# A change to a kernel

A Trainium2 kernel in raw Bass. Each change is traced through the code before it is run; then its result is given, and at the end why.

## The inputs

From the reference program:

~~~python
kernel_name = 'mk_flamingo_gated_d2_seqx_r4_393e32'
~~~

The reference program's inputs, by name, type and shape:

~~~text
x: float32 [2, 512, 256]
ctx_1024: float32 [2, 1024, 256]
mask_BxS2_ff1: float32 [2, 1024]
mask_BxS2_ik0: int32 [2, 1024]
g_xattn: float32 [2]
g_ffn: float32 [2]
L0_xattn_cos: float32 [1024, 32]
L0_xattn_sin: float32 [1024, 32]
L0_xattn_ln_lat_g: float32 [256]
L0_xattn_ln_lat_b: float32 [256]
L0_xattn_ln_ctx_g: float32 [256]
L0_xattn_ln_ctx_b: float32 [256]
L0_xattn_Wq: float32 [256, 1024]
L0_xattn_Wkv: float32 [256, 2048]
L0_xattn_Wo: float32 [1024, 256]
L0_xattn_bo: float32 [256]
L0_ffn_clip_x: float32 [1]
L0_ffn_clip_down: float32 [1]
L0_ffn_w_gate: float32 [704, 256]
L0_ffn_w_up: float32 [704, 256]
L0_ffn_w_down: float32 [256, 704]
L1_xattn_Wq: float32 [256, 256]
L1_xattn_bq: float32 [256]
L1_xattn_Wk: float32 [256, 256]
L1_xattn_bk: float32 [256]
L1_xattn_Wv: float32 [256, 256]
L1_xattn_bv: float32 [256]
L1_xattn_Wo: float32 [256, 256]
L1_xattn_bo: float32 [256]
L1_ffn_kernel: float32 [256, 256]
L1_ffn_bias: float32 [256]
L1_ffn_a: float32 [256, 16]
L1_ffn_b: float32 [16, 256]
~~~

## The kernel

This version passes the check below. Parts that the changes do not touch are left out, as marked.

~~~python
from contextlib import ExitStack
import concourse.bass as bass
from concourse import mybir
F32 = mybir.dt.float32
F32R = mybir.dt.float32r
BF16 = mybir.dt.bfloat16
I32 = mybir.dt.int32
ALU = mybir.AluOpType
ACT = mybir.ActivationFunctionType
AX = mybir.AxisListType
ABSMAX = bass.bass_isa.ReduceOp.absmax
P = 128
D = 256
KC = D // P
NB = 2
S = 512
SK = 1024
QT = S // P
KT = SK // P
NT = NB * QT
CT = NB * KT
TOK = NB * S
CTOK = NB * SK
H0 = 16
DH0 = 64
INNER = H0 * DH0
PAIRS = H0 // 2
# ... lines 28 to 30 left out
FF = 704
FT = -(-FF // P)
# ... lines 33 to 40 left out
def f32(ap):
    return ap.bitcast(F32)
class Steps:
    def __init__(self, engine, semaphore):
        self.engine, self.semaphore, self.count = engine, semaphore, 0
# ... lines 46 to 58 left out
def allocate(nc, ctx, tag):
    def sb(name, shape, dt=F32):
        return ctx.enter_context(nc.sbuf_tensor(f"{tag}_{name}", shape, dt))
    def ps(name, shape, dt=F32):
        return ctx.enter_context(nc.psum_tensor(f"{tag}_{name}", shape, dt))
    def sem(name):
        return ctx.enter_context(nc.semaphore(f"{tag}_{name}"))
# ... lines 66 to 68 left out
        last = steps.step(dve.bn_stats(stats[:, t, :], x[:, t, :]))
    steps.done(last)
    for t in range(tiles):
        last = steps.step(dve.bn_aggr(mv[:, t, :], stats[:, t, :]))
# ... lines 73 to 77 left out
        last = steps.step(dve.tensor_scalar(y[:, t, :], x[:, t, :], mv[:, t, 0:1], rstd[:, t:t + 1],
                                            ALU.subtract, ALU.mult))
    steps.done(last)
def prepare(nc, A, K):
    with ExitStack() as ctx:
        sb, ps, sem = allocate(nc, ctx, "prep")
# ... lines 84 to 89 left out
        w_rows = sb("w_rows", [P, 2, KC, D])
# ... lines 91 to 98 left out
        values = sb("values", [P, 3, S])
# ... lines 100 to 106 left out
        tr = [ps(f"tr{i}", [P, S]) for i in range(4)]
# ... lines 108 to 111 left out
        s_rows = sem("rows")
        s_tr, s_evac, s_split = sem("tr"), sem("evac"), sem("split")
# ... lines 114 to 117 left out
        chunks = ([("cos", h) for h in range(2)] + [("sin", h) for h in range(2)]
                  + [("w", m) for m in range(2)]
                  + [("raw", (k, c)) for k in range(KC) for c in range(CT // 4)]
                  + [("ctx", (k, c)) for k in range(KC) for c in range(CT // 4)]
                  + [("lat", (k, c)) for k in range(KC) for c in range(NT // 4)])
# ... lines 123 to 131 left out
        block = ctx.enter_context(nc.Block())
# ... lines 133 to 157 left out
        def _(act):
# ... lines 159 to 178 left out
            for c, (kind, index) in enumerate(chunks):
# ... lines 180 to 190 left out
                else:
# ... lines 192 to 194 left out
                    act.activation(destination(kind, index)[0], tr[c % 4][:, :], ACT.Identity,
                                   bias=ln_b[:, i, k:k + 1], scale=ln_g[:, i, k:k + 1]).then_inc(s_evac, 1)
# ... lines 197 to 204 left out
        @block.gpsimd
        def _(pool):
            pool.memset(K["ident"][:, :], 0.0).then_inc(s_ident0, 1)
            pool.memset(K["ones"][:, :], 1.0)
            pool.wait_ge(s_ident0, 1)
            pool.affine_select(out=K["ident"][:, :], in_=K["ident"][:, :], compare_op=ALU.not_equal, fill=1.0,
                               base=0, pattern=[[-1, P]], channel_multiplier=1).then_inc(s_ident, 1)
        @block.vector
        def _(dve):
            steps = Steps(dve, s_dve)
            dve.wait_ge(s_load["rot"], 32)
# ... lines 216 to 222 stand in the diff
            layer_norm_statistics(dve, None, steps, ctx_rows, CT, stats, mv, rstd, s_var, s_std)
            dve.wait_ge(s_std, 1)
            layer_norm_rows(dve, steps, ctx_rows, ctx_norm, CT, mv, rstd)
            dve.sem_inc(s_rows, 1)
            dve.wait_ge(s_load["x"], 32)
            for n, (src, dst) in enumerate(((K["x"], x_norm), (x_norm, x_norm))):
                layer_norm_statistics(dve, None, steps, src, NT, stats, mv, rstd, s_var, s_std)
                dve.wait_ge(s_std, n + 2)
                layer_norm_rows(dve, steps, src, dst, NT, mv, rstd)
            dve.sem_inc(s_rows, 1)
            dve.wait_ge(s_load["mask"], 32)
            steps.step(dve.tensor_scalar(bias[:, :], verse[:, :], 0.0, VERSE_BIAS, ALU.is_gt, ALU.mult))
# ... lines 235 to 238 left out
            dve.tensor_tensor(bias_lo, bias[:, :], f32(bias_hi), ALU.subtract).then_inc(s_bias, 1)
            for c, (kind, index) in enumerate(chunks):
                if kind not in split_kinds:
                    continue
                slot, hi, lo = destination(kind, index)
                dve.wait_ge(s_evac, c + 1)
                steps.link(dve.tensor_copy(hi, slot))
                dve.tensor_tensor(lo, slot, f32(hi), ALU.subtract).then_inc(s_split, 1)
# ... lines 247 to 255 left out
            for j in range(CT // 2):
                dve.wait_ge(s_vmm, j + 1)
                for i in range(2):
                    last = dve.tensor_tensor(K["v1"][:, 2 * j + i, :], tr[2 + j % 2][:, i * D:(i + 1) * D],
# ... lines 260 to 262 left out
        def _(pe):
            pe.wait_ge(s_ident, 1)
            for c, (kind, index) in enumerate(chunks):
# ... lines 266 to 273 left out
                for i in range(4):
                    if kind in ("cos", "sin"):
                        src = rot_quad[:, 0 if kind == "cos" else 1, 4 * index + i].rearrange("p q d -> p (q d)")
                    elif kind == "w":
                        src = w_rows[:, index, i % 2, (i // 2) * P:(i // 2 + 1) * P]
                    else:
                        k, g = index
                        rows = {"raw": ctx_rows, "ctx": ctx_norm, "lat": x_norm}[kind]
                        src = rows[:, 4 * g + i, k * P:(k + 1) * P]
# ... lines 283 to 302 left out
def attend_rotary(nc, A, K):
    with ExitStack() as ctx:
        sb, ps, sem = allocate(nc, ctx, "rot")
        w_rows = sb("w_rows", [P, KC, 3, P])
        w_hi = sb("w_hi", [P, KC, 2, P], F32R)
        w_lo = sb("w_lo", [P, KC, 2, P], F32R)
        w_v = sb("w_v", [P, KC, P])
        keys = [[sb(f"keys{b}{h}", [P, SK], F32R) for h in range(2)] for b in range(2)]
        q_hi = [[sb(f"q_hi{b}{h}", [P, S], F32R) for h in range(2)] for b in range(2)]
        q_lo = [[sb(f"q_lo{b}{h}", [P, S], F32R) for h in range(2)] for b in range(2)]
        values = [sb(f"values{b}", [P, KT, P]) for b in range(2)]
# ... lines 314 to 319 stand in the diff
        k_hi = sb("k_hi", [P, SK], F32R)
        k_lo = sb("k_lo", [P, SK], F32R)
# ... lines 322 to 352 stand in the diff
                cols = bass.ts(pair, P)
# ... lines 354 to 360 stand in the diff
                    for src, dst in ((qs_hi, q_hi), (qs_lo, q_lo)):
# ... lines 362 to 389 stand in the diff
        def _(pe):
# ... lines 391 to 413 stand in the diff
                        at = b * SK + ((chunk - 3) * 4 + t) * P
                        for k in range(KC):
                            mm = pe.matmul(out[:, t * P:(t + 1) * P], K["ctxT"][:, k, at:at + P], w_v[:, k, :],
                                           start=k == 0, stop=k == KC - 1)
                mm.then_inc(s_proj, 1)
            def score(n, b, kt):
                u = KT * n + kt
                pe.wait_ge(s_exp, u + 1)
                for h in range(2):
                    k_tile = keys[b][h][:, kt * P:(kt + 1) * P]
                    out = scores[kt % 2][:, h * S:(h + 1) * S]
                    pe.matmul(out, k_tile, q_hi[b][h][:, :], start=True, stop=False)
                    mm = pe.matmul(out, k_tile, q_lo[b][h][:, :], start=False, stop=True)
# ... lines 427 to 578 stand in the diff
                    u = KT * n + kt
# ... lines 580 to 670 stand in the diff
            for t in range(NT):
                dve.wait_ge(s_mm, t + 1)
                if t >= 2:
                    dve.wait_ge(s_out, t - 1)
                dve.tensor_tensor(part[:, t % 2, :], mm_ps[t % 2][:, :], bo[:, :], ALU.add).then_inc(s_part, 1)
                dve.wait_ge(s_part, t + 1)
                dve.scalar_tensor_tensor(out=K["x"][:, t, :], in0=part[:, t % 2, :], scalar=K["gates"][:, 0:1],
                                         in1=K["x"][:, t, :], op0=ALU.mult, op1=ALU.add).then_inc(s_out, 1)
def feed_quantised(nc, A, K):
    with ExitStack() as ctx:
        sb, ps, sem = allocate(nc, ctx, "ffq")
        w_rows = [sb("gate_rows", [P, FT, D]), sb("up_rows", [P, FT, D]), sb("down_rows", [P, KC, FF])]
# ... lines 683 to 705 left out
        part = sb("part", [P, 2, D])
        tr = [ps(f"tr{i}", [P, 2 * S], BF16) for i in range(2)]
        gu = [[ps(f"gu{i}{j}", [P, S]) for j in range(2)] for i in range(2)]
        mm_ps = [ps(f"mm{i}", [P, D]) for i in range(2)]
        s_w = [sem(f"w{i}") for i in range(3)]
        s_dve, s_var, s_std = sem("dve"), sem("var"), sem("std")
        s_wint, s_xint, s_hint = sem("wint"), sem("xint"), sem("hint")
        s_tr, s_evac, s_diag, s_bcast = sem("tr"), sem("evac"), sem("diag"), sem("bcast")
# ... lines 714 to 716 left out
        s_mm, s_part, s_out, s_zero = sem("mm"), sem("part"), sem("out"), sem("zero")
# ... lines 718 to 721 left out
        chunks = w_chunks + x_chunks
        def rows_of(t):
            return P if t < FT - 1 else FLAST
        block = ctx.enter_context(nc.Block())
        @block.sync
        def _(sp):
            for i, w in enumerate((A["w_gate"], A["w_up"])):
                sp.dma_start(w_rows[i][:, 0:FT - 1, :], w[0:(FT - 1) * P, :].rearrange("(t p) d -> p t d", p=P)) \
                    .then_inc(s_w[i], 16)
                sp.dma_start(w_rows[i][0:FLAST, FT - 1, :], w[(FT - 1) * P:FF, :]).then_inc(s_w[i], 16)
            sp.dma_start(w_rows[2][:, :, :], A["w_down"].rearrange("(o p) i -> p o i", p=P)).then_inc(s_w[2], 16)
        @block.gpsimd
        def _(pool):
            for i, part in enumerate((w_rows[0][FLAST:P, FT - 1, :], w_rows[1][FLAST:P, FT - 1, :],
                                      hidden[FLAST:P, FT - 1, :], h_max[:, :, :], w_int[2][:, :, FF:FT * P])):
                pool.memset(part, 0.0).then_inc(s_zero, 1)
                pool.wait_ge(s_zero, i + 1)
            for n, dst in enumerate((XMAX, HMAX)):
                pool.wait_ge(s_amax, n + 1)
                pool.partition_all_reduce(small[:, dst:dst + 1], small[:, 8 + n:9 + n], P, ABSMAX).then_inc(s_all, 1)
# ... lines 742 to 778 left out
            steps.link(dve.tensor_copy(ident_bf[:, :], K["ident"][:, :]))
# ... lines 780 to 795 left out
                dve.tensor_scalar(diag[:, o, :], K["ident"][:, :], w_scale[:, 2, o:o + 1], None, ALU.mult) \
# ... lines 797 to 904 left out
        sb, ps, sem = allocate(nc, ctx, "q2")
        x_norm = sb("x_norm", [P, NT, D])
        x_t = sb("x_t", [P, KC, TOK])
        w_rows = sb("w_rows", [P, KC, D])
# ... lines 909 to 916 left out
        tr = [ps(f"tr{i}", [P, S]) for i in range(4)]
        mm_ps = [ps(f"mm{i}", [P, S]) for i in range(2)]
        s_w, s_dve, s_var, s_std, s_rows = sem("w"), sem("dve"), sem("var"), sem("std"), sem("rows")
        s_tr, s_evac, s_mm, s_q, s_split, s_out = sem("tr"), sem("evac"), sem("mm"), sem("q"), sem("split"), sem("out")
        chunks = [("w", 0)] + [("x", (k, b)) for b in range(NB) for k in range(KC)]
        block = ctx.enter_context(nc.Block())
        @block.sync
        def _(sp):
            sp.dma_start(w_rows[:, :, :], A["wq1"].rearrange("(o p) i -> p o i", p=P)).then_inc(s_w, 16)
            sp.dma_start(bq[:, :], A["bq1"].rearrange("(k p) -> p k", p=P), allow_slow_non_contiguous=True).then_inc(s_w, 16)
            for j in range(KC * NB):
                b, o = j // KC, j % KC
                sp.wait_ge(s_split, j + 1)
                for part, dram in ((q_hi, K["queries_hi"]), (q_lo, K["queries_lo"])):
                    sp.dma_start(dram[o * P:(o + 1) * P, b * S:(b + 1) * S], f32(part[:, j, :])).then_inc(s_out, 16)
            sp.wait_ge(s_out, 32 * KC * NB)
# ... lines 933 to 959 left out
        def _(act):
            act.wait_ge(s_var, 1)
            act.activation(rstd[:, :], rstd[:, :], ACT.Sqrt).then_inc(s_std, 1)
            for c, (kind, index) in enumerate(chunks):
                act.wait_ge(s_tr, c + 1)
                if kind == "w":
                    dst = w_t[:, :, :].rearrange("p k o -> p (k o)")
                else:
                    k, b = index
                    dst = x_t[:, k, b * S:(b + 1) * S]
                act.activation(dst, tr[c % 4][:, :], ACT.Copy).then_inc(s_evac, 1)
# ... lines 971 to 988 left out
def attend_masked(nc, A, K):
    SMALL = 96
    HALVES = 2 * QT * 4
    AHEAD = 4
    with ExitStack() as ctx:
        sb, ps, sem = allocate(nc, ctx, "msk")
        keys = [sb(f"keys{b}", [P, 4, SK], F32R) for b in range(2)]
        queries = [sb(f"queries{b}", [P, 4, S], F32R) for b in range(2)]
        max_queries = [sb(f"max_queries{b}", [SMALL, 4, S], F32R) for b in range(2)]
        values = [sb(f"values{b}", [P, KT, 4, 2, DH1]) for b in range(2)]
        probs = [sb(f"probs{i}", [P, 2 * S]) for i in range(4)]
# ... lines 1000 to 1003 left out
        out_t = sb("out_t", [P, S])
        rden = sb("rden", [P, QT, 4])
        scores = [ps(f"scores{i}", [P, 2 * S]) for i in range(2)]
        half_ps = [ps(f"half{i}", [P, S]) for i in range(2)]
        acc = ps("acc", [P, S])
        aux = ps("aux", [P, S])
# ... lines 1010 to 1014 left out
            sem("half"), sem("red"), sem("max"), sem("neg_hi"), sem("neg"), sem("turn_max"), sem("neg_t"),
            sem("negdma"))
        s_scores, s_exp, s_av, s_values = sem("scores"), sem("exp"), sem("av"), sem("values")
        s_out_t, s_turned, s_rden, s_norm = sem("out_t"), sem("turned"), sem("rden"), sem("norm")
        parts = (("keys_hi", "queries_hi"), ("keys_hi", "queries_lo"), ("keys_lo", "queries_hi"),
                 ("keys_lo", "queries_lo"))
        block = ctx.enter_context(nc.Block())
# ... lines 1022 to 1087 left out
            def attend(n, b, kt):
                pe.wait_ge(s_exp, 16 * n + 2 * kt + 2 + 2)
                for h in range(4):
                    mm = pe.matmul(acc[32 * h:32 * h + 32, :],
                                   values[b][:, kt, h, :, :].rearrange("p a d -> p (a d)"),
                                   probs[(2 * kt + h // 2) % 4][:, (h % 2) * S:(h % 2 + 1) * S],
                                   start=kt == 0, stop=kt == KT - 1)
                mm.then_inc(s_av, 1)
# ... lines 1096 to 1182 left out
            def section(quad, b, more):
                n = 2 * quad + b
                if more:
                    stage_values(quad + b, 1 - b, 8 * n + 2)
# ... lines 1187 to 1211 left out
            def normalise(n, quad, b):
                dve.wait_ge(s_turned, n + 2)
                dve.wait_ge(s_norm, n + 1)
                turned = aux[:, :].rearrange("p (t h c) -> p t h c", t=QT, h=4)
                dve.reciprocal(rden[:, :, :], turned[:, :, :, DH1]).then_inc(s_rden, 1)
                dve.wait_ge(s_rden, n + 1)
                for qt in range(QT):
                    last = dve.tensor_tensor(
                        K["attn_rows"][:, b * QT + qt, :].rearrange("p (g h d) -> p g h d", h=4, d=DH1)[:, quad],
                        turned[:, qt, :, 0:DH1], rden[:, qt, :].unsqueeze(2).to_broadcast([P, 4, DH1]), ALU.mult)
                last.then_inc(s_norm, 1)
            def section(quad, b, more):
                n = 2 * quad + b
                if more:
                    for j in range(HALVES):
                        reduce_half(n + 1, j)
                    negate_max(n + 1)
                normalise(n, quad, b)
            each_section(dve, section)
def finish(nc, A, K):
    with ExitStack() as ctx:
        sb, ps, sem = allocate(nc, ctx, "fin")
        w_rows = sb("w_rows", [P, KC, D])
        w_t = sb("w_t", [P, KC, D])
        rows_t = sb("rows_t", [P, KC, TOK])
        bo = sb("bo", [P, D])
# ... lines 1238 to 1242 left out
        part = sb("part", [P, 2, D])
# ... lines 1244 to 1250 left out
        tr = [ps(f"tr{i}", [P, S]) for i in range(4)]
        mm_ps = [ps(f"mm{i}", [P, D]) for i in range(2)]
        low = [ps(f"low{i}", [RANK, S]) for i in range(2)]
        s_w, s_kern, s_load, s_dve, s_var, s_std, s_rows = (
            sem("w"), sem("kern"), sem("load"), sem("dve"), sem("var"), sem("std"), sem("rows"))
        s_tr, s_evac, s_mm, s_part, s_out = sem("tr"), sem("evac"), sem("mm"), sem("part"), sem("out")
        s_low, s_low_t, s_amax, s_all, s_wint, s_store = (
            sem("low"), sem("low_t"), sem("amax"), sem("all"), sem("wint"), sem("store"))
        chunks = [("w", (0, 0))] + [("attn", (k, b)) for b in range(NB) for k in range(KC)] \
            + [("x", (k, b)) for b in range(NB) for k in range(KC)]
        block = ctx.enter_context(nc.Block())
        @block.sync
        def _(sp):
            sp.dma_start(w_rows[:, :, :], A["wo1"].rearrange("(o p) i -> p o i", p=P)).then_inc(s_w, 16)
            sp.dma_start(kern[:, :, :], A["kern"].rearrange("(k p) n -> p k n", p=P)).then_inc(s_kern, 16)
            sp.dma_start(bo[:, :], A["bo1"].partition_broadcast(P)).then_inc(s_load, 16)
            sp.dma_start(ff_bias[:, :], A["ff_bias"].partition_broadcast(P)).then_inc(s_load, 16)
            sp.dma_start(lora_a[:, :, :], A["lora_a"].rearrange("(k p) n -> p k n", p=P)).then_inc(s_load, 16)
            sp.dma_start(lora_b[:, :], A["lora_b"]).then_inc(s_load, 16)
            for t in range(NT):
                sp.wait_ge(s_out, NT + t + 1)
                sp.dma_start(A["out"][t // QT, (t % QT) * P:(t % QT + 1) * P, :], y[:, t, :]).then_inc(s_store, 16)
            sp.wait_ge(s_store, 16 * NT)
        @block.gpsimd
        def _(pool):
            pool.wait_ge(s_amax, 1)
            pool.partition_all_reduce(small[:, 1:2], small[:, 0:1], P, ABSMAX).then_inc(s_all, 1)
        @block.tensor
        def _(pe):
            def turn(c):
                kind, (k, b) = chunks[c]
                if c >= 4:
                    pe.wait_ge(s_evac, c - 3)
                for i in range(4):
                    if kind == "w":
                        src = w_rows[:, i % 2, (i // 2) * P:(i // 2 + 1) * P]
                    else:
                        src = (K["attn_rows"] if kind == "attn" else x_norm)[:, b * QT + i, k * P:(k + 1) * P]
                    mm = pe.transpose(tr[c % 4][:, i * P:(i + 1) * P], src, K["ident"][:, :])
                mm.then_inc(s_tr, 1)
# ... lines 1291 to 1321 left out
        def _(act):
            def evacuate(c):
                kind, (k, b) = chunks[c]
                act.wait_ge(s_tr, c + 1)
                if kind == "w":
                    dst = w_t[:, :, :].rearrange("p k o -> p (k o)")
                else:
                    dst = (rows_t if kind == "attn" else x_t)[:, k, b * S:(b + 1) * S]
# ... lines 1330 to 1340 left out
        def _(dve):
# ... lines 1342 to 1352 left out
            dve.sem_inc(s_wint, 1)
            dve.wait_ge(s_load, 64)
            def residual(t, bias, gate, dst):
                j = t if gate == 1 else NT + t
                dve.wait_ge(s_mm, j + 1)
                if j >= 2:
                    dve.wait_ge(s_out, j - 1)
                dve.tensor_tensor(part[:, t % 2, :], mm_ps[t % 2][:, :], bias[:, :], ALU.add).then_inc(s_part, 1)
                dve.wait_ge(s_part, j + 1)
                dve.scalar_tensor_tensor(out=dst[:, t, :], in0=part[:, t % 2, :], scalar=K["gates"][:, gate:gate + 1],
                                         in1=K["x"][:, t, :], op0=ALU.mult, op1=ALU.add).then_inc(s_out, 1)
            for t in range(NT):
                residual(t, bo, 1, K["x"])
            dve.wait_ge(s_out, NT)
# ... lines 1367 to 1369 left out
            dve.sem_inc(s_rows, 1)
            for t in range(NT):
                residual(t, ff_bias, 3, y)
def gated_cross_attention(nc, A):
    with ExitStack() as ctx:
        K = {}
        for name, shape, dt in (("x", [P, NT, D], F32), ("gates", [P, 4], F32), ("clips", [P, 2], F32),
# ... lines 1377 to 1383 stand in the diff
                                    ("latT_hi", [P, KC, TOK], F32R), ("latT_lo", [P, KC, TOK], F32R),
                                    ("cosT", [P, SK], F32), ("sinT", [P, SK], F32)):
                K[name] = first.enter_context(nc.sbuf_tensor(f"first_{name}", shape, dt))
            prepare(nc, A, K)
# ... lines 1388 to 1391 left out
        with nc.sbuf_tensor("kept_attn_rows", [P, NT, D], F32) as attn_rows:
# ... lines 1393 to 1419 left out
~~~

## The check

Each version is built for the chip and then run in the instruction-level simulator with its race detector on. The run must end, and the outputs must be finite and agree with the reference within bounds. A version can fail by a data race, a semaphore race, a deadlock, NaN or inf, wrong values, a read of memory that it has not written, or a refusal by the build. The simulator fills memory that was never written with NaN and refuses most reads of bytes that still belong to an earlier tile.

## Change 1, to the kernel above

~~~diff
--- before.py
+++ after.py
@@ -216,7 +216,7 @@
             for q in range(4):
                 steps.step(dve.tensor_copy(rot_quad[:, 0, :, q, :], rot_rows[:, 0]))
                 last = steps.step(dve.tensor_scalar(rot_quad[:, 1, :, q, :], rot_rows[:, 1],
-                                                    1.0 if q % 2 == 0 else -1.0, None, ALU.mult))
+                                                    -1.0 if q % 2 == 0 else 1.0, None, ALU.mult))
             steps.done(last)
             dve.sem_inc(s_rows, 1)
             dve.wait_ge(s_load["ctx"], 32)
@@ -314,6 +314,7 @@
         probs = [sb(f"probs{i}", [P, 2 * S]) for i in range(4)]
         sum_first = sb("sum_first", [P, 2 * S])
         sum_last = sb("sum_last", [P, 2 * S])
+        swapped = sb("swapped", [P, 2, S])
         rot_a = sb("rot_a", [P, S])
         rot_b = sb("rot_b", [P, S])
         rot_k = sb("rot_k", [P, 2, S])
@@ -322,31 +323,36 @@
         qs_hi = sb("qs_hi", [P, S], F32R)
         qs_lo = sb("qs_lo", [P, S], F32R)
         out_t = sb("out_t", [P, S])
-        rden = sb("rden", [P, QT * 2])
-        out_rows = [sb(f"out_rows{b}", [P, QT, P]) for b in range(2)]
+        rden = sb("rden", [P, S])
+        out_n = [sb(f"out_n{b}", [P, S]) for b in range(2)]
         scores = [ps(f"scores{i}", [P, 2 * S]) for i in range(2)]
         proj = [ps(f"proj{i}", [P, S]) for i in range(2)]
         acc = ps("acc", [P, S])
-        aux = ps("aux", [P, S])
-        s_w, s_wsplit = sem("w"), sem("wsplit")
+        den = ps("den", [P, S])
+        s_w, s_wsplit_hi, s_wsplit = sem("w"), sem("wsplit_hi"), sem("wsplit")
         s_proj = sem("proj")
-        s_qhi, s_rotk, s_khi = sem("qhi"), sem("rotk"), sem("khi")
-        s_proj_dve, s_proj_act = sem("proj_dve"), sem("proj_act")
-        s_rot = sem("rot")
-        s_qs, s_ks = sem("qs"), sem("ks")
-        s_qdma, s_kdma = sem("qdma"), sem("kdma")
+        s_swap, s_turn_a, s_turn, s_rotk, s_khi = sem("swap"), sem("turn_a"), sem("turn"), sem("rotk"), sem("khi")
+        s_qhi, s_qs, s_ks = sem("qhi"), sem("qs"), sem("ks")
+        s_values = sem("values")
+        s_qdma, s_kdma = sem("qdma"), [sem(f"kdma{c}") for c in range(2)]
         s_scores, s_exp, s_clip = sem("scores"), sem("exp"), sem("clip")
         s_sum_first, s_sum_last, s_av = sem("sum_first"), sem("sum_last"), sem("av")
-        s_out_t, s_den, s_rden, s_turned, s_norm = sem("out_t"), sem("den"), sem("rden"), sem("turned"), sem("norm")
+        s_out_t, s_den, s_rden, s_norm = sem("out_t"), sem("den"), sem("rden"), sem("norm")
         s_store = [sem(f"store{b}") for b in range(NB)]
-        s_wsplit_hi = sem("wsplit_hi")
+        SUMS = 5
         block = ctx.enter_context(nc.Block())
         def each_section(engine, section):
-            with engine.Fori(0, PAIRS - 1) as pair:
+            for b in range(NB):
+                section(0, b, True)
+            with engine.Fori(1, PAIRS - 1) as pair:
                 for b in range(NB):
                     section(pair, b, True)
             for b in range(NB):
                 section(PAIRS - 1, b, b == 0)
+        def is_first(pair, b):
+            return isinstance(pair, int) and pair == 0 and b == 0
+        def is_last_pair(pair):
+            return isinstance(pair, int) and pair == PAIRS - 1
         @block.sync
         def _(sp):
             def load_weights(pair):
@@ -354,7 +360,7 @@
                 for m, w in enumerate((A["wq"], A["wkv"][:, 0:INNER], A["wkv"][:, INNER:2 * INNER])):
                     sp.dma_start(w_rows[:, :, m, :], w.rearrange("(k p) n -> p k n", p=P)[:, :, cols]) \
                         .then_inc(s_w, 16)
-            def spread(n, parity):
+            def spread_queries(n, parity):
                 sp.wait_ge(s_qs, n + 1)
                 for h in range(2):
                     rows = slice(h * DH0, (h + 1) * DH0)
@@ -362,28 +368,38 @@
                         for half in range(2):
                             sp.dma_start(f32(dst[parity][h][half * DH0:(half + 1) * DH0, :]), f32(src[rows, :])) \
                                 .then_inc(s_qdma, 16)
-                sp.wait_ge(s_ks, 2 * n + 2)
+            def spread_keys(n, parity, c):
+                pos = slice(c * S, (c + 1) * S)
+                sp.wait_ge(s_ks, 2 * n + c + 1)
                 for h in range(2):
                     rows = slice(h * DH0, (h + 1) * DH0)
                     for half, src in enumerate((k_hi, k_lo)):
-                        sp.dma_start(f32(keys[parity][h][half * DH0:(half + 1) * DH0, :]), f32(src[rows, :])) \
-                            .then_inc(s_kdma, 16)
+                        sp.dma_start(f32(keys[parity][h][half * DH0:(half + 1) * DH0, pos]), f32(src[rows, pos])) \
+                            .then_inc(s_kdma[c], 16)
+            def store_output(n, pair, b):
+                sp.wait_ge(s_norm, n + 2)
+                sp.dma_start(K["attended_t"][bass.ts(pair, P), b * S:(b + 1) * S], out_n[b][:, :]) \
+                    .then_inc(s_store[b], 16)
             for b in range(NB):
                 sp.sem_inc(s_store[b], 16)
             load_weights(0)
-            spread(0, 0)
+            spread_queries(0, 0)
+            for c in range(2):
+                spread_keys(0, 0, c)
             def section(pair, b, more):
                 n = 2 * pair + b
-                if more and b == 0:
+                if b == 0 and not is_last_pair(pair):
                     sp.wait_ge(s_wsplit, pair + 1)
-                    if not isinstance(pair, int):
-                        load_weights(pair + 1)
+                    load_weights(pair + 1)
                 if more:
-                    spread(n + 1, 1 - b)
-                sp.wait_ge(s_norm, n + 2)
-                sp.dma_start(K["attended"].rearrange("(t p) c -> p t c", p=P)[:, b * QT:(b + 1) * QT, bass.ts(pair, P)],
-                             out_rows[b][:, :, :]).then_inc(s_store[b], 16)
+                    spread_queries(n + 1, 1 - b)
+                if not is_first(pair, b):
+                    store_output(n - 1, pair - 1 + b, 1 - b)
+                if more:
+                    for c in range(2):
+                        spread_keys(n + 1, 1 - b, c)
             each_section(sp, section)
+            store_output(2 * PAIRS - 1, PAIRS - 1, 1)
             for b in range(NB):
                 sp.wait_ge(s_store[b], 16 * PAIRS + 16)
         @block.tensor
@@ -391,23 +407,17 @@
             def project(n, b, chunk):
                 out = proj[(b + chunk) % 2]
                 if chunk < 2:
-                    pe.wait_ge(s_proj_act, 2 * n + 1 + chunk)
+                    pe.wait_ge(s_values, 2 * n + 1 + chunk)
                 elif chunk == 2:
                     pe.wait_ge(s_qs, n + 1)
                 else:
-                    pe.wait_ge(s_proj_dve, 2 * n + chunk - 2)
-                if chunk == 0:
-                    passes = [(w, x, k) for w, x in ((w_hi, K["latT_hi"]), (w_hi, K["latT_lo"]), (w_lo, K["latT_hi"]))
-                              for k in range(KC)]
+                    pe.wait_ge(s_turn_a, 2 * n + chunk - 2)
+                if chunk < 3:
+                    at = b * S if chunk == 0 else b * SK + (chunk - 1) * S
+                    x_hi, x_lo = (K["latT_hi"], K["latT_lo"]) if chunk == 0 else (K["ctxT_hi"], K["ctxT_lo"])
+                    passes = [(w, x, k) for w, x in ((w_hi, x_hi), (w_hi, x_lo), (w_lo, x_hi)) for k in range(KC)]
                     for i, (w, x, k) in enumerate(passes):
-                        mm = pe.matmul(out[:, :], w[:, k, 0, :], x[:, k, b * S:(b + 1) * S],
-                                       start=i == 0, stop=i == len(passes) - 1)
-                elif chunk < 3:
-                    at = b * SK + (chunk - 1) * S
-                    passes = [(w, x, k) for w, x in ((w_hi, K["ctxT_hi"]), (w_hi, K["ctxT_lo"]), (w_lo, K["ctxT_hi"]))
-                              for k in range(KC)]
-                    for i, (w, x, k) in enumerate(passes):
-                        mm = pe.matmul(out[:, :], w[:, k, 1, :], x[:, k, at:at + S],
+                        mm = pe.matmul(out[:, :], w[:, k, min(chunk, 1), :], x[:, k, at:at + S],
                                        start=i == 0, stop=i == len(passes) - 1)
                 else:
                     for t in range(4):
@@ -427,152 +437,168 @@
                 mm.then_inc(s_scores, 1)
             def attend(n, b, kt):
                 pe.wait_ge(s_clip, KT * n + kt + 1)
+                if kt == 0:
+                    pe.wait_ge(s_values, 2 * n + 4)
+                    pe.wait_ge(s_out_t, n + 1)
                 for h in range(2):
                     rows = slice(h * DH0, (h + 1) * DH0)
                     mm = pe.matmul(acc[rows, :], values[b][:, kt, rows], probs[kt % 4][:, h * S:(h + 1) * S],
                                    start=kt == 0, stop=kt == KT - 1)
                 mm.then_inc(s_av, 1)
-            pe.sem_inc(s_turned, 1)
+            def denominators(n):
+                pe.wait_ge(s_norm, n + 1)
+                for i, part in enumerate((sum_first, sum_last)):
+                    pe.wait_ge((s_sum_first, s_sum_last)[i], (SUMS * (n + 2), n + 2)[i])
+                    for h in range(2):
+                        mm = pe.matmul(den[h * DH0:(h + 1) * DH0, :], K["ones"][:, 0:DH0], part[:, h * S:(h + 1) * S],
+                                       start=i == 0, stop=i == 1)
+                mm.then_inc(s_den, 1)
             pe.sem_inc(s_den, 1)
             pe.wait_ge(s_wsplit, 1)
             for chunk in range(5):
                 project(0, 0, chunk)
             def section(pair, b, more):
                 n = 2 * pair + b
-                at_step = {0: (0,), 1: (1,), 3: (2,), 4: (3,)}
                 pe.wait_ge(s_qdma, 16 * 8 * (n + 1))
-                pe.wait_ge(s_kdma, 16 * 4 * (n + 1))
-                pe.wait_ge(s_proj_act, 2 * n + 4)
-                pe.wait_ge(s_out_t, n + 1)
                 for kt in range(KT):
+                    if kt % 4 == 0:
+                        pe.wait_ge(s_kdma[kt // 4], 16 * 4 * (n + 1))
                     score(n, b, kt)
-                    if more:
-                        if kt == 0 and b == 1:
+                    if more and 2 <= kt < 7:
+                        if kt == 2 and b == 1:
                             pe.wait_ge(s_wsplit, pair + 2)
-                        for chunk in at_step.get(kt, ()):
-                            project(n + 1, 1 - b, chunk)
+                        project(n + 1, 1 - b, kt - 2)
                     if kt >= 2:
                         attend(n, b, kt - 2)
-                attend(n, b, KT - 2)
-                attend(n, b, KT - 1)
-                if more:
-                    project(n + 1, 1 - b, 4)
-                pe.wait_ge(s_sum_first, 3 * n + 3)
-                pe.wait_ge(s_sum_last, 3 * n + 6)
-                pe.wait_ge(s_norm, n + 1)
-                for qt in range(QT):
-                    for h in range(2):
-                        at = h * S + qt * P
-                        for i, part in enumerate((sum_first, sum_last)):
-                            mm = pe.matmul(aux[:, qt * 2 + h:qt * 2 + h + 1], part[:, at:at + P], K["ones"][:, 0:1],
-                                           start=i == 0, stop=i == 1)
-                mm.then_inc(s_den, 1)
-                pe.wait_ge(s_rden, n + 1)
-                pe.wait_ge(s_out_t, n + 2)
-                for qt in range(QT):
-                    mm = pe.transpose(aux[:, qt * P:(qt + 1) * P], out_t[:, qt * P:(qt + 1) * P], K["ident"][:, :])
-                mm.then_inc(s_turned, 1)
+                    elif not is_first(pair, b):
+                        attend(n - 1, 1 - b, KT - 2 + kt)
+                        if kt == 1:
+                            denominators(n - 1)
             each_section(pe, section)
+            for kt in (KT - 2, KT - 1):
+                attend(2 * PAIRS - 1, 1, kt)
+            denominators(2 * PAIRS - 1)
         @block.scalar
         def _(act):
             act.sem_inc(s_exp, 2)
-            act.sem_inc(s_proj_act, 2)
+            act.sem_inc(s_values, 2)
             act.sem_inc(s_out_t, 1)
             def queries_hi(n, b, first=False):
                 act.wait_ge(s_proj, 5 * n + 1)
                 if not first:
                     act.wait_ge(s_qdma, 16 * 8 * n)
                 act.activation(qs_hi[:, :], proj[b][:, :], ACT.Copy).then_inc(s_qhi, 1)
+            def swap_keys(n, b, c, first=False):
+                act.wait_ge(s_proj, 5 * n + 2 + c)
+                if not first:
+                    act.wait_ge(s_turn, 2 * n + c - 1)
+                for q in range(4):
+                    src, dst = slice(32 * (q ^ 1), 32 * (q ^ 1) + 32), slice(32 * q, 32 * q + 32)
+                    last = act.activation(swapped[dst, c, :], proj[(b + 1 + c) % 2][src, :], ACT.Copy)
+                last.then_inc(s_swap, 1)
             def values_out(n, b, c):
                 act.wait_ge(s_proj, 5 * n + 4 + c)
                 act.activation(values[b][:, 4 * c:4 * c + 4, :].rearrange("p t d -> p (t d)"),
-                               proj[(b + 3 + c) % 2][:, :], ACT.Copy).then_inc(s_proj_act, 1)
+                               proj[(b + 3 + c) % 2][:, :], ACT.Copy).then_inc(s_values, 1)
+            def output_out(n):
+                act.wait_ge(s_av, KT * n + KT + 4)
+                act.wait_ge(s_norm, n + 1)
+                act.activation(out_t[:, :], acc[:, :], ACT.Copy).then_inc(s_out_t, 1)
             queries_hi(0, 0, first=True)
-            values_out(0, 0, 0)
-            values_out(0, 0, 1)
+            for c in range(2):
+                swap_keys(0, 0, c, first=True)
+            for c in range(2):
+                values_out(0, 0, c)
             def section(pair, b, more):
                 n = 2 * pair + b
                 for kt in range(KT):
                     u = KT * n + kt
                     act.wait_ge(s_scores, u + 1)
                     act.wait_ge(s_av, u + 1)
-                    if kt >= 4:
-                        act.wait_ge(s_sum_first, 3 * n + (1, 1, 2, 3)[kt - 4])
+                    if kt in (2, 3):
+                        act.wait_ge(s_sum_last, n + 1)
                     else:
-                        act.wait_ge(s_sum_last, 3 * n + (1, 1, 2, 3)[kt])
+                        act.wait_ge(s_sum_first, SUMS * n + {0: 4, 1: 5, 4: 6, 5: 6, 6: 7, 7: 8}[kt])
                     act.activation(probs[kt % 4][:, :], scores[kt % 2][:, :], ACT.Exp, scale=DH0 ** -0.5) \
                         .then_inc(s_exp, 1)
-                    if more and kt == 0:
-                        queries_hi(n + 1, 1 - b)
-                    if more and kt == 5:
-                        values_out(n + 1, 1 - b, 0)
-                act.wait_ge(s_av, KT * n + KT + 4)
-                act.wait_ge(s_turned, n + 1)
-                act.activation(out_t[:, :], acc[:, :], ACT.Copy).then_inc(s_out_t, 1)
-                if more:
-                    values_out(n + 1, 1 - b, 1)
+                    if kt == 1 and not is_first(pair, b):
+                        output_out(n - 1)
+                    if more:
+                        if kt == 2:
+                            queries_hi(n + 1, 1 - b)
+                        elif kt in (3, 4):
+                            swap_keys(n + 1, 1 - b, kt - 3)
+                        elif kt in (5, 6):
+                            values_out(n + 1, 1 - b, kt - 5)
             each_section(act, section)
+            output_out(2 * PAIRS - 1)
         @block.gpsimd
         def _(pool):
             pool.sem_inc(s_av, 4)
+            pool.sem_inc(s_sum_first, SUMS)
             def section(pair, b, more):
                 n = 2 * pair + b
-                for kt in range(1, 4):
+                for kt in range(1, SUMS + 1):
                     pool.wait_ge(s_clip, KT * n + kt + 1)
                     if kt == 1:
                         pool.wait_ge(s_den, n + 1)
                         pool.tensor_tensor(sum_first[:, :], probs[0][:, :], probs[1][:, :], ALU.add) \
                             .then_inc(s_sum_first, 1)
                     else:
-                        pool.wait_ge(s_sum_first, 3 * n + kt - 1)
-                        pool.tensor_tensor(sum_first[:, :], sum_first[:, :], probs[kt][:, :], ALU.add) \
+                        pool.wait_ge(s_sum_first, SUMS * (n + 1) + kt - 1)
+                        pool.tensor_tensor(sum_first[:, :], sum_first[:, :], probs[kt % 4][:, :], ALU.add) \
                             .then_inc(s_sum_first, 1)
             each_section(pool, section)
         @block.vector
         def _(dve):
-            dve.sem_inc(s_sum_last, 3)
+            dve.sem_inc(s_sum_last, 1)
             dve.sem_inc(s_norm, 1)
-            def split_weights(pair):
-                dve.wait_ge(s_w, 48 * (pair + 1))
-                dve.tensor_copy(w_v[:, :, :], w_rows[:, :, 2, :])
-                dve.tensor_copy(w_hi[:, :, :, :], w_rows[:, :, 0:2, :]).then_inc(s_wsplit_hi, 1)
-                dve.wait_ge(s_wsplit_hi, pair + 1)
-                dve.tensor_tensor(w_lo[:, :, :, :], w_rows[:, :, 0:2, :], f32(w_hi[:, :, :, :]), ALU.subtract) \
-                    .then_inc(s_wsplit, 1)
+            def split_weights(pair, step):
+                if step == 0:
+                    dve.wait_ge(s_w, 48 * (pair + 1))
+                    dve.tensor_copy(w_v[:, :, :], w_rows[:, :, 2, :])
+                    dve.tensor_copy(w_hi[:, :, :, :], w_rows[:, :, 0:2, :]).then_inc(s_wsplit_hi, 1)
+                else:
+                    dve.wait_ge(s_wsplit_hi, pair + 1)
+                    dve.tensor_tensor(w_lo[:, :, :, :], w_rows[:, :, 0:2, :], f32(w_hi[:, :, :, :]), ALU.subtract) \
+                        .then_inc(s_wsplit, 1)
             def queries_lo(n, b):
                 dve.wait_ge(s_qhi, n + 1)
                 dve.tensor_tensor(qs_lo[:, :], proj[b][:, :], f32(qs_hi[:, :]), ALU.subtract).then_inc(s_qs, 1)
-            def turn_keys(n, b, c, part, first=False):
+            def turn_keys(n, b, c, first=False):
                 pos = slice(c * S, (c + 1) * S)
-                chunk = proj[(b + 1 + c) % 2]
-                if part == 0:
-                    dve.wait_ge(s_proj, 5 * n + 2 + c)
-                    if not first or c > 0:
-                        dve.wait_ge(s_rotk, 2 * n + c)
-                    if not first:
-                        dve.wait_ge(s_ks, 2 * n + c - 1)
-                    dve.tensor_tensor(rot_a[:, :], chunk[:, :], K["cosT"][:, pos], ALU.mult)
-                for q in (0, 1) if part == 0 else (2, 3):
-                    src, dst = slice(32 * (q ^ 1), 32 * (q ^ 1) + 32), slice(32 * q, 32 * q + 32)
-                    last = dve.tensor_tensor(rot_b[dst, :], chunk[src, :], K["sinT"][src, pos], ALU.mult)
-                if part == 1:
-                    last.then_inc(s_proj_dve, 1)
-                    dve.wait_ge(s_proj_dve, 2 * n + c + 1)
-                    dve.tensor_tensor(rot_k[:, c, :], rot_a[:, :], rot_b[:, :], ALU.add).then_inc(s_rotk, 1)
-            def split_keys(n, c, first=False):
-                pos = slice(c * S, (c + 1) * S)
+                dve.wait_ge(s_swap, 2 * n + c + 1)
+                if not first or c > 0:
+                    dve.wait_ge(s_rotk, 2 * n + c)
+                dve.tensor_tensor(rot_a[:, :], proj[(b + 1 + c) % 2][:, :], K["cosT"][:, pos], ALU.mult) \
+                    .then_inc(s_turn_a, 1)
+                dve.tensor_tensor(rot_b[:, :], swapped[:, c, :], K["sinT"][:, pos], ALU.mult).then_inc(s_turn, 1)
+                dve.wait_ge(s_turn, 2 * n + c + 1)
+                if not first:
+                    dve.wait_ge(s_ks, 2 * n + c - 1)
+                dve.tensor_tensor(rot_k[:, c, :], rot_a[:, :], rot_b[:, :], ALU.add).then_inc(s_rotk, 1)
                 dve.wait_ge(s_rotk, 2 * n + c + 1)
-                if c == 0 and not first:
-                    dve.wait_ge(s_kdma, 16 * 4 * n)
+                if not first:
+                    dve.wait_ge(s_kdma[c], 16 * 4 * n)
                 dve.tensor_copy(k_hi[:, pos], rot_k[:, c, :]).then_inc(s_khi, 1)
                 dve.wait_ge(s_khi, 2 * n + c + 1)
                 dve.tensor_tensor(k_lo[:, pos], rot_k[:, c, :], f32(k_hi[:, pos]), ALU.subtract).then_inc(s_ks, 1)
-            split_weights(0)
+            def invert(n, part):
+                dve.wait_ge(s_den, n + 2)
+                half = slice(part * S // 2, (part + 1) * S // 2)
+                if part == 0:
+                    dve.wait_ge(s_norm, n + 1)
+                dve.reciprocal(rden[:, half], den[:, half]).then_inc(s_rden, 1)
+            def normalise(n, pair, b):
+                dve.wait_ge(s_out_t, n + 2)
+                dve.wait_ge(s_rden, 2 * n + 2)
+                dve.wait_ge(s_store[b], 16 * pair + 16)
+                dve.tensor_tensor(out_n[b][:, :], out_t[:, :], rden[:, :], ALU.mult).then_inc(s_norm, 1)
+            for step in range(2):
+                split_weights(0, step)
             queries_lo(0, 0)
             for c in range(2):
-                turn_keys(0, 0, c, 0, first=True)
-                turn_keys(0, 0, c, 1, first=True)
-                split_keys(0, c, first=True)
+                turn_keys(0, 0, c, first=True)
             def section(pair, b, more):
                 n = 2 * pair + b
                 for kt in range(KT):
@@ -580,91 +606,56 @@
                     slot = probs[kt % 4]
                     dve.wait_ge(s_exp, u + 3)
                     dve.tensor_scalar(slot[:, :], slot[:, :], EXP_HI, EXP_LO, ALU.min, ALU.max).then_inc(s_clip, 1)
-                    if kt >= 5:
-                        dve.wait_ge(s_clip, u + 1)
-                        if kt == 5:
-                            dve.wait_ge(s_den, n + 1)
-                            dve.tensor_tensor(sum_last[:, :], probs[0][:, :], probs[1][:, :], ALU.add) \
-                                .then_inc(s_sum_last, 1)
-                        else:
-                            dve.wait_ge(s_sum_last, 3 * n + kt - 6 + 4)
-                            dve.tensor_tensor(sum_last[:, :], sum_last[:, :], slot[:, :], ALU.add) \
-                                .then_inc(s_sum_last, 1)
-                    if more:
-                        if kt == 1:
-                            queries_lo(n + 1, 1 - b)
-                        if kt in (2, 4):
-                            if kt == 4:
-                                split_keys(n + 1, 0)
-                            turn_keys(n + 1, 1 - b, kt // 2 - 1, 0)
-                        if kt in (3, 5):
-                            turn_keys(n + 1, 1 - b, kt // 2 - 1, 1)
-                        if kt == 6:
-                            split_keys(n + 1, 1)
-                dve.wait_ge(s_den, n + 2)
-                dve.wait_ge(s_norm, n + 1)
-                dve.reciprocal(rden[:, :], aux[:, 0:2 * QT]).then_inc(s_rden, 1)
-                dve.wait_ge(s_rden, n + 1)
-                dve.wait_ge(s_turned, n + 2)
-                dve.wait_ge(s_store[b], 16 * pair + 16)
-                dve.tensor_tensor(out_rows[b][:, :, :].rearrange("p t (h d) -> p (t h) d", h=2),
-                                  aux[:, :].rearrange("p (t h d) -> p (t h) d", t=QT, h=2),
-                                  rden[:, :].unsqueeze(2).to_broadcast([P, 2 * QT, DH0]), ALU.mult) \
-                    .then_inc(s_norm, 1)
-                if more and b == 0 and not isinstance(pair, int):
-                    dve.wait_ge(s_proj, 5 * n + 10)
-                    split_weights(pair + 1)
+                    if kt < 2 and b == 1 and more:
+                        if kt == 0:
+                            dve.wait_ge(s_proj, 5 * n + 5)
+                        split_weights(pair + 1, kt)
+                    if kt in (2, 3) and not is_first(pair, b):
+                        invert(n - 1, kt - 2)
+                    if kt == 2 and more:
+                        queries_lo(n + 1, 1 - b)
+                    if kt == 3 and not is_first(pair, b):
+                        normalise(n - 1, pair - 1 + b, 1 - b)
+                    if kt in (4, 5) and more:
+                        turn_keys(n + 1, 1 - b, kt - 4)
+                dve.wait_ge(s_clip, KT * n + KT)
+                dve.wait_ge(s_den, n + 1)
+                dve.tensor_tensor(sum_last[:, :], probs[2][:, :], probs[3][:, :], ALU.add).then_inc(s_sum_last, 1)
             each_section(dve, section)
+            n = 2 * PAIRS - 1
+            for part in range(2):
+                invert(n, part)
+            normalise(n, PAIRS - 1, 1)
 def project_first(nc, A, K):
     with ExitStack() as ctx:
         sb, ps, sem = allocate(nc, ctx, "wo0")
-        rows = sb("rows", [P, NT, INNER])
         rows_t = sb("rows_t", [P, INNER // P, TOK])
         w = sb("w", [P, INNER // P, D])
         bo = sb("bo", [P, D])
         part = sb("part", [P, 2, D])
-        tr = [ps(f"tr{i}", [P, S]) for i in range(4)]
         mm_ps = [ps(f"mm{i}", [P, D]) for i in range(2)]
-        s_w, s_bo, s_rows = sem("w"), sem("bo"), [sem(f"rows{t}") for t in range(NT)]
-        s_tr, s_evac, s_mm, s_part, s_out = sem("tr"), sem("evac"), sem("mm"), sem("part"), sem("out")
-        chunks = [(b, i) for b in range(NB) for i in range(INNER // P)]
+        s_w, s_bo, s_rows = sem("w"), sem("bo"), [sem(f"rows{i}") for i in range(4)]
+        s_mm, s_part, s_out = sem("mm"), sem("part"), sem("out")
         block = ctx.enter_context(nc.Block())
         @block.sync
         def _(sp):
-            for t in range(NT):
-                sp.dma_start(rows[:, t, :], K["attended"][t * P:(t + 1) * P, :]).then_inc(s_rows[t], 16)
             sp.dma_start(w[:, :, :], A["wo"].rearrange("(i p) n -> p i n", p=P)).then_inc(s_w, 16)
+            for i in range(4):
+                at = slice(i * TOK // 4, (i + 1) * TOK // 4)
+                sp.dma_start(rows_t[:, :, at], K["attended_t"].rearrange("(i p) t -> p i t", p=P)[:, :, at]) \
+                    .then_inc(s_rows[i], 16)
             sp.dma_start(bo[:, :], A["bo"].partition_broadcast(P)).then_inc(s_bo, 16)
         @block.tensor
         def _(pe):
-            def turn(c):
-                b, i = chunks[c]
-                if c >= 4:
-                    pe.wait_ge(s_evac, c - 3)
-                for t in range(QT):
-                    if i == 0:
-                        pe.wait_ge(s_rows[b * QT + t], 16)
-                    mm = pe.transpose(tr[c % 4][:, t * P:(t + 1) * P], rows[:, b * QT + t, i * P:(i + 1) * P],
-                                      K["ident"][:, :])
-                mm.then_inc(s_tr, 1)
-            def product(t):
-                pe.wait_ge(s_evac, INNER // P * (t // QT + 1))
+            pe.wait_ge(s_w, 16)
+            for t in range(NT):
+                pe.wait_ge(s_rows[t // 2], 16)
                 if t >= 2:
                     pe.wait_ge(s_part, t - 1)
                 for i in range(INNER // P):
                     mm = pe.matmul(mm_ps[t % 2][:, :], rows_t[:, i, t * P:(t + 1) * P], w[:, i, :],
                                    start=i == 0, stop=i == INNER // P - 1)
                 mm.then_inc(s_mm, 1)
-            for c in range(len(chunks)):
-                turn(c)
-            pe.wait_ge(s_w, 16)
-            for t in range(NT):
-                product(t)
-        @block.scalar
-        def _(act):
-            for c, (b, i) in enumerate(chunks):
-                act.wait_ge(s_tr, c + 1)
-                act.activation(rows_t[:, i, b * S:(b + 1) * S], tr[c % 4][:, :], ACT.Copy).then_inc(s_evac, 1)
         @block.vector
         def _(dve):
             dve.wait_ge(s_bo, 16)
@@ -1377,7 +1368,7 @@
                                 ("ident", [P, P], F32), ("ones", [P, P], F32), ("v1", [P, CT, D], F32)):
             K[name] = ctx.enter_context(nc.sbuf_tensor(f"kept_{name}", shape, dt))
         for name, shape in (("keys_hi", [D, CTOK]), ("keys_lo", [D, CTOK]), ("queries_hi", [D, TOK]),
-                            ("queries_lo", [D, TOK]), ("attended", [TOK, INNER]), ("key_bias", [NB, 2, 4, SK])):
+                            ("queries_lo", [D, TOK]), ("attended_t", [INNER, TOK]), ("key_bias", [NB, 2, 4, SK])):
             K[name] = nc.dram_tensor(f"scratch_{name}", shape, F32, kind="Internal").ap()
         with ExitStack() as first:
             for name, shape, dt in (("ctxT", [P, KC, CTOK], F32), ("ctxT_hi", [P, KC, CTOK], F32R), ("ctxT_lo", [P, KC, CTOK], F32R),
~~~

### Trace

1. Hunks in order.
- `rot_quad[:, 1, :, q, :]`: the sign alternation is flipped, hence the sign of `sinT`.
- Allocation: adds `swapped` [P,2,S], `rden` [P,S] and `out_n`; removes `out_rows`. PSUM `aux` becomes `den`.
- Semaphores: adds `s_swap`, `s_turn_a`, `s_turn`, `s_values`; `s_kdma` becomes two; `SUMS = 5`.
- `each_section`: pair 0 is peeled, the loop runs over 1..6, and pair 7 stays peeled.
- SP: queries and keys are spread separately, and the store of section n-1 is issued in section n.
- PE: the last two attends and the denominators of n-1 move into section n; the transposes go.
- ACT: the quadrant swap is added. Pool: five additions. DVE: turning, inversion and normalising are rearranged.
- `project_first`: reads `attended_t` directly, with no transposes.
- The DRAM scratch becomes [INNER, TOK].

2. Does the rotation keep its value? Before, quadrant q=0 took `chunk[src]*sinT[src]` with src quadrant 1, sign -1. Now `swapped[dst 0]` holds proj quadrant 1, multiplied by `sinT[dst 0]`, whose sign is now -1. For q=1 the sign was that of quadrant 0, +1, and is now quadrant 1's own, +1. The magnitudes repeat over q, since `rot_quad` copies the same rows into each q. Both edits cancel.

3. Space. Kept: x 8192, v1 16384, ident and ones 1024, gates and clips 24, giving 25624. First: three ctxT 49152, two latT 16384, cos and sin 8192, giving 73728. Rotary: weights 8192, keys 16384, q_hi and q_lo 16384, values 8192, probs 16384, sums 8192, swapped 4096, rot_a and rot_b 4096, rot_k 4096, k_hi and k_lo 8192, qs 4096, out_t 2048, rden 2048, out_n 4096, giving 106496. The total is 205848 against 212992 (the Trainium skill's SBUF page: about 208 KiB usable). It fits by about 7,000 bytes. PSUM: scores 4 banks, proj 2, acc 1, den 1, exactly 8.

4. Probs slots. Does Exp overwrite a slot still being read? `s_sum_first` starts at 5, and section n brings it from 5(n+1) to 5(n+2). Pool reads slots 0+1, 2, 3, 0, 1. Exp kt=0 waits 5n+4, the fourth addition of n-1, which read slot 0. kt=1 waits 5n+5, slot 1. kt=2,3 wait `s_sum_last` n+1, which starts at 1 and so covers the sum of section n-1. kt=4,5 wait 5n+6 (0+1 of this section), kt=6 5n+7, kt=7 5n+8. PE reads: `s_av` u+1 with start 4 means attend u-4 is complete. Six tiles in `sum_first` plus kt 6 and 7 in `sum_last` make all eight.

5. The proj banks, section n to m=n+1 with b'=1-b. Chunk 0 writes proj[b'], last used by chunk 3 of n; wait `s_values` 2m+1 = 2n+3, which is values_out(n,0). Chunk 1 waits 2n+4, values_out(n,1). Chunk 2 reuses chunk 0's bank and waits `s_qs` m+1, queries_lo(m), itself behind `s_qhi`. Chunk 3 reuses chunk 1's bank: ACT swap and DVE rot_a read it; `turn_keys` waits `s_swap` 2m+1 before rot_a, and PE waits `s_turn_a` 2m+1. Chunk 4 waits 2m+2. ACT and DVE therefore never read one bank together, which the PSUM page would make a collision.

6. acc and out_t. attend(n,0) waits `s_out_t` n+1; start 1, so output_out(n-1) is done. output_out(n-1) waits `s_av` 8n+4, all eight attends of n-1, and `s_norm` n, so normalise(n-2) has read out_t. values[1-b] is rewritten at ACT kt=5, after that same `s_av` wait at kt=1, so attend(n-1,7) has read it.

7. den. denominators(n-1) waits `s_norm` n, `s_sum_first` 5(n+1) and `s_sum_last` n+1. It writes partitions 0:64 and 64:128, distinct quadrants, so the two `start` flags do not clear each other's bits (PSUM page, per bank × quadrant). The `ones` block of 64 columns spreads each head's sum over its 64 rows, matching acc. invert(n-1) waits `s_den` n+1. normalise waits `s_rden` 2n, and the next denominators(n) waits `s_norm` n+1. Pool's first addition and DVE's sum_last in section n both wait `s_den` n+1, so PE has read the sums.

8. Turning. swapped[c] is rewritten after `s_turn` 2m+c-1, the previous use of that c. rot_a and rot_b wait `s_rotk` 2m+c. The add waits `s_turn` 2m+c+1; rot_a precedes rot_b on the strict FIFO Vector queue, so its completion is covered. rot_k[c] waits `s_ks` 2m+c-1. k_hi and k_lo wait `s_kdma[c]` 64m: four DMAs of 16 per section and c. PE waits 64(n+1) at kt=0 and kt=4. Can later DMAs fill that count early? spread_keys(n+1,1) needs chunk 2 of n+1, issued after the kt=4 wait, and DVE itself waits for the full 64(n+1) first. It cannot.
The swap reads PSUM quadrants and writes SBUF at 32-aligned partitions on ScalarE; both operands are fp32 and step one row per partition. Each one-input copy falls under no quadrant rule of the Vector page.

9. Weights. At b=1, kt=0, DVE waits `s_proj` 5n+5, all projections up to n, then `s_w` 48(pair+2). SP loaded pair+1 in section (pair,0) after `s_wsplit` pair+1. PE waits `s_wsplit` pair+2 at kt=2. Loads run for pairs 1..7, splits likewise; section (7,1) has `more` false and splits nothing.

10. Is there a cycle? Section 0: PE projects chunks 0,1; chunk 2 needs queries_lo(0); chunk 3 needs turn_a 1, behind ACT swap c=0; chunk 4 needs turn_a 2, behind swap c=1, which needs only chunk 2. ACT runs values_out after both swaps, so nothing loops.
Middle section n: PE kt=0,1 need only clips of n-1, then denominators needs DVE's end of n-1, which waits `s_den` n, already given. ACT kt=1 output_out follows attend(n-1,7). PE kt=2 chunk 0, ACT queries_hi, DVE kt=2 queries_lo, PE kt=4 chunk 2, ACT kt=4 swap, DVE kt=5 turn, PE kt=6 chunk 4, ACT kt=6 values. At PE kt=5 chunk 3 needs DVE kt=4, whose swap is at ACT kt=3. DVE kt=5 needs Exp 5, whose score precedes chunk 3 on PE. SP: queries (DVE kt=2), store (DVE kt=3), keys (DVE kt=4,5), the same order as its producers.
Last: denominators(15) waits `s_norm` 16, from DVE section 15 kt=3. output_out(15) waits 132 = 4+128. The final normalise gives `s_norm` 17, which the last store_output waits for.

11. Stores. normalise(n-1) uses pair' = pair-1+b and buffer 1-b: at b=0 the previous pair, b'=1; at b=1 the same pair, b'=0. It waits `s_store` 16·pair'+16, the previous store of that buffer. Final counts are 16+128 = `16 * PAIRS + 16`. In the loop pair ≥ 1, so the row start is never negative.

12. `project_first`. attended_t row i·128+p, column b·S+s lands in rows_t[p,i,token], the transposed layout the product needs. Each load covers 256 tokens; tile t waits `s_rows[t // 2]`. Tile t waits `s_part` t-1, so the bank of t-2 has been read. `s_tr` and `s_evac` have no remaining printed wait. Whether left-out lines still name `attended` is not visible.

13. Weighing: every new wait matches its producer, layouts and space agree, and no cycle appears. The riskiest new access is Exp of section n+1 over a slot Pool or DVE still sums, closed by `SUMS * n + {0: 4, 1: 5, ...}[kt]` and `act.wait_ge(s_sum_last, n + 1)`. The forecast is a pass; the remaining doubt lies with the builder's handling of the new ScalarE swap and the register expressions.

Verdict before the run: it passes the check (chance of passing: 88 in 100).

### Result

The version passed the check.

## Why change 1 passed

A near version failed with a data race:

~~~text
RaceCondition: Single-core race (core 0)
READ(rot_out_n0) without proper synchronization with prior op WRITE(rot_out_n0) which is DVE instruction #216, but this READ is only synchronized with DVE instructions through #213. The current op is SDMA packets on HWDGE queue of SP (qSPDynamicHW) engines 0,1,2,3,4,5,6,7,8,9,10,11,12,13,14,15 (#76 on engine 0).
Prior Instruction I-2367 : DVE TensorTensor wait:S[rot_store0]>=16 out=[dt.float32@rot_out_n0_set:[[512, 128], [1, 512]]] in=[dt.float32@rot_out_t_set:[[512, 128], [1, 512]], dt.float32@rot_rden_set:[[512, 128], [1, 512]]] op=AluOpType.mult  update:S[rot_norm]++1
[cut]
~~~

From that version to this one:

~~~diff
--- before.py
+++ after.py
@@ -217,5 +217,5 @@
                 steps.step(dve.tensor_copy(rot_quad[:, 0, :, q, :], rot_rows[:, 0]))
                 last = steps.step(dve.tensor_scalar(rot_quad[:, 1, :, q, :], rot_rows[:, 1],
-                                                    1.0 if q % 2 == 0 else -1.0, None, ALU.mult))
+                                                    -1.0 if q % 2 == 0 else 1.0, None, ALU.mult))
             steps.done(last)
             dve.sem_inc(s_rows, 1)
@@ -378,5 +378,5 @@
                             .then_inc(s_kdma[c], 16)
             def store_output(n, pair, b):
-                sp.wait_ge(s_norm, n + 1)
+                sp.wait_ge(s_norm, n + 2)
                 sp.dma_start(K["attended_t"][bass.ts(pair, P), b * S:(b + 1) * S], out_n[b][:, :]) \
                     .then_inc(s_store[b], 16)
~~~

The easiest place to break is the store of `out_n`, which section n+1 now issues on SP while DVE is still to write it. `s_norm` starts at 1 through `dve.sem_inc(s_norm, 1)`, and `normalise(n)` raises it to n+2. So `sp.wait_ge(s_norm, n + 2)` is the first value that proves the write, and the last store needs 17 for n = 15.

The near version waited for n+1. For n = 0 the initial increment alone meets that wait. Its message names a READ of `rot_out_n0` by SP's DMA against the TensorTensor that waits `S[rot_store0]>=16` and updates `rot_norm`. That is `normalise(0)`, DVE #216.

The DMA was ordered only through #213. This is likely `queries_lo(2)`, which SP had already awaited through `s_qs` in `spread_queries`. It is followed by the kt=3 clip, the second `invert` half and `normalise`, a distance of three.

The deciding rule comes from the code's count and the message: a semaphore with a starting credit of 1 proves its n-th producer only at n+2. On a chip the near version could store stale rows (not run).

The trace in hindsight. The forecast was right. The pass rests on steps 2 to 12. For the line that failed in the near version, only step 10 counts it, and only for the last store ("`s_norm` 17"). Step 11 checks the `s_store` counts and not the `s_norm` wait of each store, and step 13 ranks the probs slots as riskiest instead.

Step 10 is false in "PE kt=0,1 need only clips of n-1": PE at kt=0 also waits `s_qdma` 128(n+1), `s_kdma[0]` 64(n+1) and `s_exp` 8n+1. These come from earlier work, so no cycle follows.

The other counts agree on recount. The doubt in step 12 about left-out lines naming `attended`, and those in step 13 about the ScalarE swap and register expressions, are settled by the pass for the build and simulator only.

To carry over. When a store is moved into a later section and its semaphore starts with a credit, compute the value after that store's own producer for n = 0 and compare it with the wait.
